# A change to a kernel

A Trainium2 kernel in raw Bass. Each change is traced through the code before it is run; then its result is given, and at the end why.

## The inputs

From the reference program:

~~~python
kernel_name = 'mk_gnn_ffn_d2_gnn_r8_4d6b20'
~~~

The reference program's inputs, by name, type and shape:

~~~text
x: float32 [1250, 512]
src: int32 [21250]
dst: int32 [21250]
L0_gnn_W: float32 [512, 512]
L0_gnn_b: float32 [512]
L0_gnn_gamma: float32 [512]
L0_gnn_beta: float32 [512]
L0_ffn_Wq: float32 [512, 1024]
L0_ffn_bq: float32 [1024]
L0_ffn_keys: float32 [8, 2, 256, 64]
L0_ffn_w_down: float32 [65536, 512]
L0_ffn_w_up: float32 [65536, 512]
L1_gnn_W: float32 [512, 512]
L1_gnn_b: float32 [512]
L1_ffn_W: float32 [8, 512, 512]
~~~

## The kernel

This version passes the check below. Parts that the changes do not touch are left out, as marked.

~~~python
from contextlib import ExitStack
import numpy as np
import concourse.bass as bass
from concourse import mybir
F32 = mybir.dt.float32
F16 = mybir.dt.float16
I32 = mybir.dt.int32
I16 = mybir.dt.int16
U32 = mybir.dt.uint32
ALU = mybir.AluOpType
ACT = mybir.ActivationFunctionType
AX = mybir.AxisListType
P = 128
N = 1250
D = 512
E = 21250
NT = -(-N // P)
NPAD = NT * P
LAST = N - (NT - 1) * P
FT = D // P
H = 8
NK = 256
HK = H * 8
EPS = 1e-5
BPS = 4
# ... lines 26 to 30 left out
CHUNKS = [(0, 512), (512, 512), (1024, N - 1024)]
CODE_CHUNKS = [(0, 512), (512, 512), (1024, NPAD - 1024)]
GS = 2
NG = HK // GS
# ... lines 35 to 44 left out
UNITS = [(f, c0, n) for c0, n in CHUNKS for f in range(FT)]
NU = len(UNITS)
class Places:
    def __init__(self, y_stats, y_inv, y_norm, y_copy, y_keep, queries, q_lag, scores, s_lag, m_lag, sums):
        self.y_stats, self.y_root, self.y_inv, self.y_norm, self.y_flip = y_stats, y_stats, y_inv, y_norm, y_norm
        self.y_copy, self.y_keep = y_copy, y_keep
        self.queries, self.q_copy = queries, [q + q_lag for q in queries]
        self.scores = scores
# ... lines 53 to 55 left out
        self.sums, self.best, self.place, self.codes = sums, sums + 1, sums + 2, sums + 3
        self.match, self.rows, self.index, self.exps, self.softmax = sums + 4, sums + 5, sums + 6, sums + 5, sums + 11
STEADY = Places(-36, -32, -32, -28, 2, [8 * c - 28 for c in range(4)], 4, [4 * h - 24 for h in range(H)], 4, 3, 13)
FIRST = Places(-6, -4, -3, -1, 1, [0, 2, 6, 8], 1, [2 * h + 2 for h in range(H)], 1, 1, 19)
# ... lines 60 to 65 left out
TWO_BANKS = (PAIRED - 1) * NU + 6
UNIT_MM, UNIT_ADD, WIDEN = {}, {}, {}
for p_ in range(PAIRED + 1):
    step_, add_ = (5, 6) if p_ < PAIRED - 1 else (3, 4) if p_ < PAIRED else (1, 3)
    for u_ in range(NU):
        m_ = (2 * p_ + 2) * NG + 17 + step_ * u_ if p_ < PAIRED else (NT - 1) * NG + 20 + u_
        UNIT_MM[m_], UNIT_ADD[m_ + add_] = p_ * NU + u_, p_ * NU + u_
        if u_ % FT == 0:
            WIDEN[m_ - min(step_, 3)] = 3 * p_ + u_ // FT
class Net:
    pass
def lay_out(nc, ctx, k):
    def sb(name, cols, dt=F32, rows=P):
        return ctx.enter_context(nc.sbuf_tensor(name, [rows, cols], dt))
# ... lines 80 to 83 left out
    k.outT = sb("outT", FT * NPAD)
# ... lines 85 to 87 left out
    k.qT = sb("qT", H // 2 * P)
    k.gt = sb("gt", D)
    k.h1bc = sb("h1bc", 2 * D)
    k.sca = sb("sca", 2 * NK)
    k.diag = sb("diag", DB * GS * P)
# ... lines 93 to 101 left out
    k.em = k.outT[0:NS, 0:2 * SPAN].bitcast(I32)
    k.emf = k.outT[0:NS, 2 * SPAN:4 * SPAN]
# ... lines 104 to 109 left out
    k.ohs = k.outT[:, :].bitcast(F16)
    k.ohb = k.diag[:, :].bitcast(F16)
    k.far = k.gt[:, :].bitcast(F16)
    k.dsum = k.yT[:, 0:2 * P]
    k.dg = k.outT[:, 0:NT * P]
    k.wq = k.qk[:, 0:4096]
# ... lines 116 to 122 stand in the diff
    k.upper = k.y[:, 0:P]
    k.ones1 = k.y[:, P:2 * P]
    k.xb = [k.x[:, r * NPAD:r * NPAD + ROW] for r in range(XR)]
    k.zT = [k.yT, k.gt]
    k.ident = sb("ident", P)
    k.eps = sb("eps", 1)
    k.thr = sb("thr", NT)
    k.thri = sb("thri", NT, I32)
    k.qcol = sb("qcol", 2, rows=NS)
    k.qcoli = sb("qcoli", 1, I32, rows=NS)
    k.lt = sb("lt", 2 * NT, rows=NT)
    k.iota8 = sb("iota8", 8)
    k.iota8h = sb("iota8h", 8, F16)
    k.iota8i = sb("iota8i", 8, I32)
    k.bins = sb("bins", BINS - 1)
    k.par = sb("par", 4 * FT + H)
    k.mm = sb("mm", 2, rows=NS)
    k.ov = k.big[0:NS, 2304:2304 + 4 * NT]
    k.lh = sb("lh", 4, rows=NT)
    k.row = sb("row", 3 * NT, rows=1)
    k.bnd = sb("bnd", 3 * NT, I32, rows=1)
# ... lines 144 to 147 left out
    k.degin = sb("degin", NT)
    k.deg = sb("deg", 3 * NT)
    k.dsq = sb("dsq", 3 * NT)
    k.dri = sb("dri", 3 * NT)
    k.comb = sb("comb", NT)
    k.bst = sb("bst", FT * 3 * 6)
# ... lines 154 to 159 stand in the diff
    k.hco = sb("hco", 2)
    k.yco = sb("yco", 4)
    k.top = sb("top", 2 * HK)
    k.topi = sb("topi", 2 * HK, U32)
    k.topf = sb("topf", 2 * HK, F16)
    k.best = sb("best", HK)
    k.pos = sb("pos", HK, U32)
    k.posab = sb("posab", 2 * HK, U32)
    k.posf = sb("posf", 2 * HK, F16)
    k.iab = sb("iab", 2 * HK)
    k.pick = sb("pick", 2 * H * 64)
    k.all = k.pick[:, 0:H * 64]
    k.sc = [k.sca[:, :], k.pick[:, H * 64:2 * H * 64]]
    k.pickh = k.pick[:, 0:H * 64].bitcast(F16)
    k.idx = [sb(f"idx{b}", HK, I32) for b in range(2)]
    k.sm = sb("sm", HK)
    k.ex = k.sm
    k.ssum = sb("ssum", 2 * H)
    k.prob = sb("prob", 2 * HK)
    k.inner = sb("inner", HK)
    def piece(at, n):
        return k.pick[:, at:at + n]
    k.gtb = piece(0, NT * (BINS - 1))
    k.mem = piece(80, NT)
    k.sel = piece(96, NT * BINS)
    k.rank = piece(176, NT * BINS)
    k.cnt = piece(256, (NT + 1) * BINS)
    k.cmp = piece(344, BINS * NT)
    k.tiles = piece(424, BINS)
    k.base = piece(432, BINS)
    k.lt8 = piece(440, BINS * BINS)
    k.posn = piece(504, NT)
    k.binf = piece(520, SLOTS)
    k.cmps = piece(544, SLOTS * BINS)
    k.iotas = piece(704, SLOTS)
    k.iotasi = piece(724, SLOTS).bitcast(I32)
    k.bini = piece(744, SLOTS).bitcast(I32)
    k.posi = piece(764, NT).bitcast(I32)
    k.ids = piece(774, NT).bitcast(I32)
    k.oid = [piece(784 + r, 1).bitcast(I32) for r in range(XR)]
    k.used = piece(790, 1)
    k.less = piece(791, 1)
    k.begun = piece(792, ROUNDS)
    k.fullf = piece(802, 1)
    k.rounds = piece(804, 2).bitcast(I32)
    k.last_full = piece(806, 1).bitcast(I32)
    def ps(name, cols, dt=F32):
        return ctx.enter_context(nc.psum_tensor(name, [P, cols], dt))
    k.acc = [ps(f"acc{s}", 3 * 512) for s in range(2)]
    k.tr = [ps(f"tr{s}", 512) for s in range(2)]
    banks = [k.acc[s][:, b * 512:(b + 1) * 512] for s in range(2) for b in range(3)]
    k.TK = [k.tr[0][:, :], k.tr[1][:, :]]
    k.YT = banks[1]
    k.G = [banks[0], banks[1]]
    k.ZB = banks[0:2]
    k.RK = banks[4:6]
    k.Q = banks[1]
    k.S = k.acc[1][:, 0:1024].rearrange("p (c n) -> p c n", c=2)
    k.slot = [k.big[:, s * 1024:(s + 1) * 1024] for s in range(16)]
    k.slot += [k.AT[:, NT * NPAD // 2 + s * 1024:NT * NPAD // 2 + (s + 1) * 1024] for s in range(RING * GS - 16)]
    k.few = k.AT[:, 0:NT * NPAD // 2].bitcast(I16)
# ... lines 221 to 226 stand in the diff
        k.nc = nc
        lay_out(nc, ctx, k)
        def sem(name):
            return ctx.enter_context(nc.semaphore(name))
        k.consts = sem("consts")
        k.stage_zero = sem("stage_zero")
# ... lines 233 to 237 left out
        k.par_in = sem("par_in")
# ... lines 239 to 268 left out
        k.dinvB_ready = sem("dinvB_ready")
        k.agg_ready = sem("agg_ready")
        k.aggT_done = sem("aggT_done")
        k.out_ready = sem("out_ready")
        k.outT_done = sem("outT_done")
        k.bnvar_ready = sem("bnvar_ready")
# ... lines 275 to 280 stand in the diff
        k.y_kept = sem("y_kept")
        k.sc_ready = sem("sc_ready")
        k.unlooped = sem("unlooped")
        k.few_ready = sem("few_ready")
        k.wide_ready = sem("wide_ready")
        k.g_ready = sem("g_ready")
        k.g_used = sem("g_used")
        k.tk_ready = sem("tk_ready")
        k.x1_done = sem("x1_done")
# ... lines 290 to 297 left out
        k.qT_done = sem("qT_done")
        k.s_ready = sem("s_ready")
        k.topk_done = sem("topk_done")
        k.idx_ready = sem("idx_ready")
        k.exp_in = sem("exp_in")
# ... lines 303 to 349 left out
def sync_program(sp, k):
# ... lines 351 to 360 left out
    sp.dma_start(k.x[0:LAST, (NT - 1) * D:NT * D], k.x_d[(NT - 1) * P:N, :]).then_inc(k.x_in, 16)
    sp.wait_ge(k.stage_zero, 1)
    zeros = k.zs_d.rearrange("(p t) c -> p (t c)", p=P)
    for c0 in range(0, SLOTS * ROW, 2 * NPAD):
        n = min(2 * NPAD, SLOTS * ROW - c0)
        sp.dma_start(zeros[:, c0:c0 + n], k.stage[:, 0:n]).then_inc(k.cleared, 16)
    sp.dma_start(k.w0.rearrange("p (f n) -> p f n", n=D),
                 k.w0t_d.rearrange("(f p) n -> p f n", p=P)).then_inc(k.w_in, 16)
    sp.dma_start(k.par[:, :], k.par_d).then_inc(k.par_in, 16)
    sp.dma_start(k.wq.rearrange("p (f n) -> p f n", n=H * P),
                 k.wq_d.rearrange("(f p) n -> p f n", p=P)).then_inc(k.wq_in, 16)
    sp.dma_start(k.keys, k.keys_d).then_inc(k.keys_in, 16)
    sp.wait_ge(k.grp_done, NT * NG + RING)
    sp.wait_ge(k.x2_done, NT)
    sp.dma_start(k.b1, k.b1_d.partition_broadcast(P)).then_inc(k.b1_in, 16)
    for f in range(FT):
# ... lines 377 to 395 left out
    for r in range(XR):
        sp.wait_ge(k.stored[r], landed[0 if r < XR // 2 else 1])
        sp.sem_inc(k.finished, 1)
def pool_program(pool, k):
    pool.memset(k.ei, NO_NODE).then_inc(k.edges_pre, 1)
    pool.memset(k.x[:, (NT - 1) * D:NT * D], 0.0).then_inc(k.xpad, 1)
    pool.memset(k.ident[:, :], 0.0)
# ... lines 403 to 405 left out
    pool.memset(k.eps[:, :], EPS)
# ... lines 407 to 411 left out
    pool.affine_select(out=k.ident[:, :], in_=k.ident[:, :], compare_op=ALU.not_equal, fill=1.0, base=0,
# ... lines 413 to 419 left out
    pool.tensor_copy(k.iota8h[:, :], k.iota8i[:, :])
    pool.drain()
    pool.tensor_scalar(k.qcol[:, 0:1], k.qcoli[:, :], -FAR, None, ALU.add)
    pool.tensor_scalar(k.qcol[:, 1:2], k.qcoli[:, :], 1.0, None, ALU.add)
    pool.tensor_scalar(k.bins[:, :], k.iota8[:, 0:BINS - 1], 0.5, -1.5, ALU.mult, ALU.add)
# ... lines 425 to 432 stand in the diff
            if n == 8:
                pool.wait_ge(k.few_ready, 1)
            for s in range(GS):
                j = g * GS + s
                pool.indirect_dma_start(
                    out=k.slot[r * GS + s], out_offset=None, in_=k.wdu_d,
                    in_offset=bass.IndirectOffsetOnAxis(ap=k.idx[i % 2][:, j:j + 1], axis=0),
# ... lines 440 to 452 left out
    for t in range(NT):
        tile_ = k.x[:, t * D:(t + 1) * D]
        pool.tensor_tensor(tile_, tile_, k.b1, ALU.add).then_inc(k.xb_ready, 1)
    pool.wait_ge(k.g_ready, (PAIRED + 2) * NU)
    pool.tensor_scalar(k.zxv[:, :, 2 * D:ROW], k.ids.unsqueeze(2), -1.0, ID0, ALU.mult, ALU.add)
# ... lines 458 to 463 left out
    def store(m, r):
        pool.wait_ge(k.x4_done, m + 3)
        pool.sem_inc(k.x4_seen, 1)
        pool.indirect_dma_start(out=k.out_d, out_offset=bass.IndirectOffsetOnAxis(ap=k.oid[r], axis=0),
                                in_=k.xb[r][:, D:2 * D], in_offset=None, bounds_check=N - 1,
# ... lines 469 to 478 left out
def act_program(act, k):
    copy = ACT.Copy
    act.wait_ge(k.consts, 1)
    act.wait_ge(k.edgeT_ready, 1)
    for c, table in enumerate((k.key, k.neg)):
        ins = act.activation(table.rearrange("p (q b) -> p b q", b=BPS),
                             k.tr[c][:, 0:BPS * NS].rearrange("p (b q) -> p b q", b=BPS), copy)
    ins.then_inc(k.edgeT_done, 1)
    act.wait_ge(k.row_ready, 1)
    act.activation(k.row[:, :], k.tr[0][0:1, 0:3 * NT], copy).then_inc(k.lh_ready, 1)
    def near(t, n, shift):
        q = k.nc.s_assert_within(act.snap(n + shift), 0, NS - 1,
                                 skip_runtime_bounds_check_because="first <= n < end, so lo <= q < hi <= NS")
        half = act.snap((n & 1) * (BPS * P))
        quarter = act.snap((n & 3) * (BPS * P))
        act.wait_ge(k.oh_used, n * BPS + BPS)
        for b in range(BPS):
            act.activation(k.far[:, bass.ds(half + b * P, P)], k.iota[:, NPAD + t * P:NPAD + (t + 1) * P], ACT.Abs,
                           bias=k.neg[:, bass.ds(q * BPS + b, 1)])
        act.drain()
        act.activation(k.ohb[:, bass.ds(quarter, BPS * P)], k.far[:, bass.ds(half, BPS * P)], ACT.Relu, bias=k.ones[:, 0:1],
                       scale=-1.0).then_inc(k.ohb_ready, 1)
    def keep_counts(t):
        at = k.AT[:, :].rearrange("p (j c) -> p j c", c=NPAD)
        act.wait_ge(k.acc_ready, t + 1)
        act.activation(at[:, :, t * P:(t + 1) * P], k.acc[t % 2][:, 0:NPAD].rearrange("p (j c) -> p j c", c=P),
                       copy).then_inc(k.at_done, 1)
# ... lines 506 to 515 left out
    def degree_roots(t0, t1, n):
        act.wait_ge(k.degs_ready, n)
        act.activation(k.dsq[:, 0:2 * NT].rearrange("p (c t) -> p c t", c=2)[:, :, t0:t1],
                       k.deg[:, 0:2 * NT].rearrange("p (c t) -> p c t", c=2)[:, :, t0:t1],
                       ACT.Sqrt).then_inc(k.degsq_ready, 1)
    act.wait_ge(k.stats0, 1)
    act.activation(k.rs[:, 0:NT], k.mv[:, NT:2 * NT], ACT.Sqrt, bias=k.eps[:, :]).then_inc(k.sd0_ready, 1)
# ... lines 523 to 527 left out
    act.activation(k.dinvB[:, 0:512], k.tr[0][:, :], copy)
    act.activation(k.dinvB[:, 512:1024], k.tr[1][:, :], copy).then_inc(k.dinvB_ready, 1)
    act.wait_ge(k.dinvB_psum, 2)
    act.activation(k.dinvB[:, 1024:NPAD], k.tr[0][:, 0:NPAD - 1024], copy).then_inc(k.dinvB_ready, 1)
    act.wait_ge(k.dego_ready, 1)
    act.activation(k.dsq[:, 2 * NT:3 * NT], k.deg[:, 2 * NT:3 * NT], ACT.Sqrt).then_inc(k.degosq_ready, 1)
    for t in range(NT):
        act.wait_ge(k.unlooped, t + 1)
        act.activation(k.few[:, t * NPAD:(t + 1) * NPAD] if t else k.few0, k.AT[:, t * NPAD:(t + 1) * NPAD], copy)
# ... lines 537 to 556 stand in the diff
    def x_root(i):
        act.wait_ge(k.xvar_ready, i + 1)
        act.activation(k.tsd[:, 1:2], k.tmv[:, 3:4], ACT.Sqrt, bias=k.eps[:, :]).then_inc(k.xsd_ready, 1)
    def copy_yT(i):
        act.wait_ge(k.yt_ready, i + 1)
        act.activation(k.yT[:, :], k.YT, copy).then_inc(k.yT_done, 1)
    def y_norm(i):
        act.wait_ge(k.yco_ready, i + 1)
        act.activation(k.y[:, :], k.x[:, i * D:(i + 1) * D], ACT.Identity, bias=k.yco[:, i % 2 * 2 + 1:i % 2 * 2 + 2],
                       scale=k.yco[:, i % 2 * 2:i % 2 * 2 + 1]).then_inc(k.y_ready, 1)
# ... lines 567 to 572 stand in the diff
        act.wait_ge(k.q_ready, 4 * i + c + 1)
        if 2 * c + i * H >= 4:
            act.wait_ge(k.s_ready, i * H + 2 * c - 2)
        for h in (2 * c, 2 * c + 1):
            act.activation(k.qT[:, (h % 4) * P:(h % 4 + 1) * P], k.Q[:, (h % 4) * P:(h % 4 + 1) * P], ACT.Identity,
                           bias=k.par[:, 4 * FT + h:4 * FT + h + 1]).then_inc(k.qT_done, 1)
    def copy_scores(i, h):
        act.wait_ge(k.s_ready, i * H + h + 1)
        if i * H + h >= 2:
            act.wait_ge(k.topk_done, i * H + h - 1)
        act.activation(k.sc[h % 2].rearrange("p (c n) -> p c n", c=2), k.S[:, :, 0:NK], copy).then_inc(k.sc_ready, 1)
    def widen(q):
        c0, n = CHUNKS[q % 3]
        if q >= 2:
            act.wait_ge(k.g_ready, (q - 1) * FT)
        for s, j in enumerate(UNIT_TILES[q // 3]):
            at = (q % 2) * 1024 + s * 512
            ins = act.activation(k.wide[:, at:at + n], k.few[:, j * NPAD + c0:j * NPAD + c0 + n], copy)
        ins.then_inc(k.wide_ready, 1)
    def x_norm(i):
# ... lines 593 to 595 left out
        act.activation(k.h1[i % 3], k.x[:, i * D:(i + 1) * D], ACT.Identity, bias=k.hco[:, 1:2],
                       scale=k.hco[:, 0:1]).then_inc(k.ht_ready, 1)
    def exps(i):
        act.wait_ge(k.exp_in, i + 1)
        act.activation(k.ex[:, :], k.sm[:, :], ACT.Exp).then_inc(k.exp_done, 1)
    def search_step(i, at, g):
        if g == at.y_root:
            y_root(i)
        if g == at.y_norm:
            y_norm(i)
        if g == at.y_copy:
            copy_yT(i)
        if g == at.y_keep:
            keep_y(i)
        if g in at.q_copy:
            copy_q(i, at.q_copy.index(g))
        if g in at.s_copy:
            copy_scores(i, at.s_copy.index(g))
        if g == at.exps:
            exps(i)
    def tile(i):
        for g in range(NG):
# ... lines 618 to 621 left out
            for j, at, place in at_search(i, g):
                search_step(j, at, place)
            n = i * NG + g
            if n in WIDEN:
                widen(WIDEN[n])
            act.wait_ge(k.inner_ready, n + 1)
            act.wait_ge(k.grp_done, n + 1 - DB + RING)
            for s in range(GS):
                j = g * GS + s
                c = (n % DB) * GS + s
# ... lines 632 to 642 stand in the diff
        tile(i)
    x_root(NT - 1)
    x_norm(NT - 1)
    for q in range(3 * PAIRED + 3, 3 * PAIRED + 6):
        widen(q)
    with act.Fori(0, NT) as t:
        act.wait_ge(k.var4_ready, t + 1)
        act.activation(k.rs[:, bass.ds(t, 1)], k.mv[:, bass.ds(t + NT, 1)], ACT.Sqrt,
                       bias=k.eps[:, :]).then_inc(k.sd4_ready, 1)
    def copy_zT(m, par):
        act.wait_ge(k.zt_ready, m + 1)
        act.activation(k.zT[par][:, :], k.ZB[par], copy).then_inc(k.zT_done, 1)
# ... lines 655 to 663 left out
def dve_program(dve, k):
# ... lines 665 to 668 left out
    dve.tensor_scalar(k.em, k.ei, P - 1, None, ALU.bitwise_and)
    dve.drain()
    dve.tensor_reduce(k.mm[:, 0:1], k.ef[:, 0:SPAN], AX.X, ALU.min)
    dve.tensor_reduce(k.mm[:, 1:2], k.ef[:, 0:SPAN], AX.X, ALU.max)
# ... lines 673 to 678 left out
    dve.tensor_scalar(b, k.thr[0:NS, :], float(P), k.mm[:, 0:1], ALU.add, ALU.is_gt)
    dve.drain()
    dve.tensor_tensor(a, a, b, ALU.mult)
    dve.drain()
    dve.tensor_scalar(low, a, k.qcol[:, 0:1], FAR, ALU.mult, ALU.add)
    dve.tensor_scalar(high, a, k.qcol[:, 1:2], None, ALU.mult)
# ... lines 685 to 689 left out
    dve.scalar_tensor_tensor(key, es, -float(NPAD), ed, ALU.add, ALU.add)
    dve.drain()
    dve.tensor_tensor(neg, md, ed, ALU.subtract)
    dve.tensor_tensor(key, key, ms, ALU.subtract)
# ... lines 694 to 697 left out
    lo, hi, ln, pos = (k.lh[:, c:c + 1] for c in range(4))
# ... lines 699 to 720 left out
        ins = dve.bn_aggr(mv[:, t, :], k.st[:, 6 * t:6 * t + 6])
    ins.then_inc(k.stats0, 1)
    dve.wait_ge(k.edgeT_done, 1)
    def marks(t, n, shift):
        q = k.nc.s_assert_within(dve.snap(n + shift), 0, NS - 1,
                                 skip_runtime_bounds_check_because="first <= n < end, so lo <= q < hi <= NS")
        half = dve.snap((n & 1) * (BPS * NPAD))
        for c in range(BPS):
            if c % 2 == 0:
                dve.wait_ge(k.oh_used, n * BPS + c + 2 + 2 * BPS)
            dve.tensor_scalar(k.ohs[:, bass.ds(half + c * NPAD, NPAD)], k.iota[:, t * P:t * P + NPAD], k.key[:, bass.ds(q * BPS + c, 1)], None,
                              ALU.is_equal).then_inc(k.oh_ready, 1)
    def sum_counts(t):
# ... lines 734 to 736 left out
        dve.tensor_reduce(k.dsum[:, (t % 2) * P:(t % 2 + 1) * P],
                          k.AT[:, :].rearrange("p (j c) -> p c j", c=NPAD)[:, t * P:(t + 1) * P, :],
                          AX.X, ALU.add).then_inc(k.dsum_ready, 1)
# ... lines 740 to 750 left out
    def degrees(t0, t1):
        def both(table):
            return table[:, 0:2 * NT].rearrange("p (c t) -> p c t", c=2)[:, :, t0:t1]
        dve.wait_ge(k.indeg_ready, t1)
        dve.tensor_scalar(k.deg[:, t0:t1], k.tr[1][:, t0:t1], 1.0, None, ALU.add)
        dve.tensor_scalar(k.deg[:, NT + t0:NT + t1], k.tr[1][:, t0:t1], 1.0, None, ALU.max)
        dve.drain().then_inc(k.degs_ready, 1)
        if t0 == 0:
            dve.wait_ge(k.sd0_ready, 1)
            dve.reciprocal(k.rs[:, NT:2 * NT], k.rs[:, 0:NT])
        dve.wait_ge(k.degsq_ready, 1 if t0 == 0 else 2)
        dve.reciprocal(both(k.dri), both(k.dsq))
        dve.drain()
        dve.tensor_tensor(k.comb[:, t0:t1], k.rs[:, NT + t0:NT + t1], k.dri[:, t0:t1], ALU.mult)
        dve.drain()
    def scaled_rows(t):
        loops = k.AT[:, t * NPAD + t * P:t * NPAD + (t + 1) * P]
        dve.tensor_tensor(loops, loops, k.ident[:, :], ALU.add)
        dve.tensor_scalar(k.h0[:, t * D:(t + 1) * D], k.x[:, t * D:(t + 1) * D], k.mv[:, t:t + 1],
                          k.comb[:, t:t + 1], ALU.subtract, ALU.mult)
# ... lines 771 to 779 left out
    dve.tensor_scalar(k.pq[:, 0:NT], k.rs[:, NT:2 * NT], 1.0, None, ALU.add)
    dve.tensor_tensor(k.pq[:, NT:2 * NT], k.rs[:, NT:2 * NT], k.mv[:, 0:NT], ALU.mult)
    for t in range(NT):
        dve.tensor_scalar(k.dg[:, t * P:(t + 1) * P], k.ident[:, :], k.dri[:, t:t + 1], None, ALU.mult)
    dve.drain().then_inc(k.dg_ready, 1)
    dve.tensor_reduce(k.degin[:, :], k.AT[:, :].rearrange("p (j c) -> p j c", c=NPAD), AX.X, ALU.add)
    dve.drain()
    dve.tensor_scalar(k.deg[:, 2 * NT:3 * NT], k.degin[:, :], -1.0, 1.0, ALU.add, ALU.max)
    dve.drain().then_inc(k.dego_ready, 1)
    for t in range(NT):
        tile = k.x[:, t * D:(t + 1) * D]
        dve.tensor_scalar(tile, tile, k.pq[:, t:t + 1], k.pq[:, NT + t:NT + t + 1], ALU.mult, ALU.subtract)
# ... lines 792 to 828 stand in the diff
        dve.bn_stats(k.tst[:, 0:6], k.x[:, i * D:(i + 1) * D])
        dve.drain()
        dve.bn_aggr(k.tmv[:, 0:4:2], k.tst[:, 0:6]).then_inc(k.yvar_ready, 1)
    def y_inv(i):
        dve.wait_ge(k.ysd_ready, i + 1)
        inv = k.yco[:, i % 2 * 2:i % 2 * 2 + 1]
        dve.reciprocal(inv, k.tsd[:, 0:1])
        dve.drain()
        dve.scalar_tensor_tensor(k.yco[:, i % 2 * 2 + 1:i % 2 * 2 + 2], k.tmv[:, 0:1], -1.0, inv, ALU.mult,
                                 ALU.mult).then_inc(k.yco_ready, 1)
    def x_add(i):
        dve.wait_ge(k.grp_done, i * NG + NG + RING)
        tile = k.x[:, i * D:(i + 1) * D]
        dve.tensor_tensor(tile, tile, k.O[i % 2], ALU.add).then_inc(k.x2_done, 1)
    def x_stats(i):
# ... lines 844 to 846 left out
        dve.bn_aggr(k.tmv[:, 1:4:2], k.tst[:, 6:12]).then_inc(k.xvar_ready, 1)
    def x_inv(i):
        dve.wait_ge(k.xsd_ready, i + 1)
        dve.reciprocal(k.tsd[:, 3:4], k.tsd[:, 1:2])
        dve.drain()
        dve.tensor_tensor(k.hco[:, 0:1], k.tsd[:, 3:4], k.dri[:, i + 2 * NT:i + 2 * NT + 1], ALU.mult)
        dve.drain()
        dve.scalar_tensor_tensor(k.hco[:, 1:2], k.tmv[:, 1:2], -1.0, k.hco[:, 0:1], ALU.mult,
                                 ALU.mult).then_inc(k.hco_ready, 1)
    def add_unit(n):
        f, c0, cols = UNITS[n % NU]
        piece = k.agg1[:, f * NPAD + c0:f * NPAD + c0 + cols]
        bank = k.G[n % 2 if n >= TWO_BANKS else 0][:, 0:cols]
        dve.wait_ge(k.g_ready, n + 1)
        if n < NU:
            dve.tensor_copy(piece, bank).then_inc(k.g_used, 1)
        else:
            dve.tensor_tensor(piece, piece, bank, ALU.add).then_inc(k.g_used, 1)
    def maxes(i, h):
        dve.wait_ge(k.sc_ready, i * H + h + 1)
        for c in range(2):
            dve.max(k.top[:, c * HK + h * 8:c * HK + h * 8 + 8], k.sc[h % 2][:, c * NK:(c + 1) * NK])
    def finds(i, h):
        dve.drain()
        for c in range(2):
            ins = dve.max_index(k.topi[:, c * HK + h * 8:c * HK + h * 8 + 8],
                                k.top[:, c * HK + h * 8:c * HK + h * 8 + 8], k.sc[h % 2][:, c * NK:(c + 1) * NK])
        ins.then_inc(k.topk_done, 1)
    def sums():
        dve.drain()
        shape = [P, H, 8, 8]
        t1 = k.top[:, 0:HK].rearrange("p (h a) -> p h a", h=H).unsqueeze(3).to_broadcast(shape)
        t2 = k.top[:, HK:2 * HK].rearrange("p (h b) -> p h b", h=H).unsqueeze(2).to_broadcast(shape)
        dve.tensor_tensor(k.all.rearrange("p (h a b) -> p h a b", h=H, a=8), t1, t2, ALU.add)
        dve.tensor_copy(k.topf[:, :], k.topi[:, :])
    def best():
# ... lines 883 to 889 left out
    def codes():
        dve.drain()
        best = k.best[:, :].rearrange("p (h a) -> p h a", a=8)
        dve.tensor_tensor(k.sm[:, :].rearrange("p (h a) -> p h a", a=8), best,
                          best[:, :, 0:1].to_broadcast([P, H, 8]), ALU.subtract).then_inc(k.exp_in, 1)
# ... lines 895 to 903 left out
    def rows():
# ... lines 905 to 908 left out
    def index(i):
# ... lines 910 to 912 left out
        dve.scalar_tensor_tensor(k.idx[i % 2][:, :], k.iab[:, 0:HK], float(NK), k.iab[:, HK:2 * HK],
                                 ALU.mult, ALU.add).then_inc(k.idx_ready, 1)
    def softmax(i):
        dve.wait_ge(k.exp_done, i + 1)
        ex = k.ex[:, :].rearrange("p (h a) -> p h a", a=8)
        dve.tensor_reduce(k.ssum[:, 0:H], ex, AX.X, ALU.add)
        dve.drain()
        dve.reciprocal(k.ssum[:, H:2 * H], k.ssum[:, 0:H])
        dve.drain()
        dve.tensor_tensor(k.prob[:, (i % 2) * HK:(i % 2 + 1) * HK].rearrange("p (h a) -> p h a", a=8), ex,
                          k.ssum[:, H:2 * H].unsqueeze(2).to_broadcast([P, H, 8]), ALU.mult)
        dve.drain()
    def search_step(i, at, g):
        if g == at.y_stats:
            y_stats(i)
        if g == at.y_inv:
            y_inv(i)
        if g in at.maxes:
            maxes(i, at.maxes.index(g))
        if g in at.finds:
            finds(i, at.finds.index(g))
        if g == at.sums:
            sums()
        if g == at.best:
            best()
        if g == at.place:
            place()
        if g == at.codes:
            codes()
        if g == at.match:
            match()
        if g == at.rows:
            rows()
        if g == at.index:
            index(i)
        if g == at.softmax:
            softmax(i)
    def tile(i):
        for g in range(NG):
            n = i * NG + g
# ... lines 953 to 960 left out
            for j, at, place_ in at_search(i, g):
                search_step(j, at, place_)
# ... lines 963 to 966 left out
            for s in range(GS):
                j = g * GS + s
                row = k.slot[r * GS + s][:, 0:D]
                ins = dve.tensor_tensor_reduce(
                    out=row, in0=row, in1=k.Y[i % 2],
# ... lines 972 to 981 stand in the diff
    for i in range(NT):
        tile(i)
    for n in range(NT * NG, NT * NG + 4):
        if n in UNIT_ADD:
            add_unit(UNIT_ADD[n])
# ... lines 987 to 992 left out
    def normed_row(t):
        dve.wait_ge(k.sd4_ready, t + 1)
        dve.reciprocal(k.rs[:, NT + t:NT + t + 1], k.rs[:, t:t + 1])
        dve.drain()
        dve.tensor_scalar(k.zx[t][:, 0:D], k.zx[t][:, D:2 * D], k.mv[:, t:t + 1], k.rs[:, NT + t:NT + t + 1],
                          ALU.subtract, ALU.mult)
    for t in range(NT):
        dve.wait_ge(k.g1_ready, t + 1)
        dve.wait_ge(k.xb_ready, t + 1)
        dve.scalar_tensor_tensor(k.zx[t][:, D:2 * D], k.tr[t % 2][:, :], k.dri[:, NT + t:NT + t + 1],
                                 k.x[:, t * D:(t + 1) * D], ALU.mult, ALU.add).then_inc(k.x3_done, 1)
# ... lines 1004 to 1007 left out
        else:
            dve.wait_ge(k.e_consts, 1)
            dve.tensor_tensor(k.lt8.rearrange("p (a b) -> p a b", a=BINS),
                              k.iota8[:, :].unsqueeze(1).to_broadcast([P, BINS, BINS]),
                              k.iota8[:, :].unsqueeze(2).to_broadcast([P, BINS, BINS]), ALU.is_lt)
        dve.drain()
        dve.bn_aggr(mv[:, t, :], k.st[:, 6 * t:6 * t + 6]).then_inc(k.var4_ready, 1)
# ... lines 1015 to 1017 left out
    dve.tensor_tensor(gtb, k.bins[:, :].unsqueeze(1).to_broadcast([P, NT, BINS - 1]),
                      k.zxv[:, :, 0:1].to_broadcast([P, NT, BINS - 1]), ALU.is_lt)
    dve.drain()
    dve.tensor_reduce(k.mem, gtb, AX.X, ALU.add)
    dve.drain()
    sel = k.sel.rearrange("p (t b) -> p t b", t=NT)
    dve.tensor_tensor(sel, k.iota8[:, :].unsqueeze(1).to_broadcast([P, NT, BINS]),
                      k.mem.unsqueeze(2).to_broadcast([P, NT, BINS]), ALU.is_equal).then_inc(k.sel_ready, 1)
# ... lines 1026 to 1028 left out
    for t in range(NT):
        dve.tensor_tensor(k.cnt[:, (t + 1) * BINS:(t + 2) * BINS], k.cnt[:, t * BINS:(t + 1) * BINS],
                          k.RK[1][:, t * BINS:(t + 1) * BINS], ALU.add)
# ... lines 1032 to 1077 left out
    dve.sem_inc(k.x4_done, 2)
# ... lines 1079 to 1086 left out
def pe_program(pe, k):
    ident = k.ident[:, :]
# ... lines 1089 to 1091 left out
        ins = pe.transpose(k.acc[0][0:NT, c * NS:(c + 1) * NS], k.ov[:, (2 + c) * NT:(3 + c) * NT],
                           k.ident[0:NS, 0:NS])
# ... lines 1094 to 1103 left out
    pe.matmul(k.tr[0][0:1, NT:3 * NT], k.lh[:, 2:3], k.lt[:, :], start=True, stop=True).then_inc(k.row_ready, 1)
    pe.wait_ge(k.bounds_ready, 2)
    pe.sem_inc(k.oh_used, 4 * BPS)
# ... lines 1107 to 1110 left out
    def counts(t):
        acc = k.acc[t % 2]
# ... lines 1113 to 1116 left out
        def step(n_step, begin):
            half = pe.snap((n_step & 1) * (BPS * NPAD))
            quarter = pe.snap((n_step & 3) * (BPS * P))
            pe.wait_ge(k.ohb_ready, n_step + 1)
            for b in range(BPS):
                pe.wait_ge(k.oh_ready, n_step * BPS + b + 1)
                for c0, n in CODE_CHUNKS:
                    ins = pe.matmul(acc[:, c0:c0 + n], k.ohb[:, bass.ds(quarter + b * P, P)],
                                    k.ohs[:, bass.ds(half + b * NPAD + c0, n)],
# ... lines 1126 to 1132 left out
        for c0, n in CODE_CHUNKS:
            ins = pe.matmul(acc[:, c0:c0 + 1], k.zero[:, 0:P], k.zero[:, 0:1], start=False, stop=True)
# ... lines 1135 to 1139 left out
    def piece(f, s, t, c0, n):
        return pe.matmul(k.acc[s][:, c0:c0 + n], k.h0[:, t * D + f * P:t * D + (f + 1) * P],
                         k.AT[:, t * NPAD + c0:t * NPAD + c0 + n], start=(t == 0), stop=(t == NT - 1))
    pe.wait_ge(k.at_done, NT - 1)
    for t in range(NT - 1):
        pe.wait_ge(k.h0_ready, t + 1)
        for c0, n in CHUNKS[0:2]:
            piece(0, 0, t, c0, n)
# ... lines 1148 to 1150 left out
    for t in range(NT - 1):
        piece(0, 0, t, *CHUNKS[2])
    pe.wait_ge(k.h0_ready, NT)
    for c0, n in CHUNKS:
        ins = piece(0, 0, NT - 1, c0, n)
    ins.then_inc(k.agg_ready, 1)
    pe.wait_ge(k.dg_ready, 1)
    for t in range(8):
        ins = pe.matmul(k.tr[t // 4][:, (t % 4) * P:(t % 4 + 1) * P], k.ones, k.dg[:, t * P:(t + 1) * P],
# ... lines 1160 to 1162 left out
    for t in range(8, NT):
        ins = pe.matmul(k.tr[0][:, (t - 8) * P:(t - 7) * P], k.ones, k.dg[:, t * P:(t + 1) * P],
                        start=True, stop=True)
    ins.then_inc(k.dinvB_psum, 1)
    for f in range(1, FT):
        if f >= 2:
            pe.wait_ge(k.aggT_done, f - 1)
# ... lines 1170 to 1196 stand in the diff
            ins = pe.transpose(k.YT[:, f * P:(f + 1) * P], k.y[:, f * P:(f + 1) * P], ident)
        ins.then_inc(k.yt_ready, 1)
    def queries(i, c):
        pe.wait_ge(k.yT_done, i + 1)
        if c:
            pe.wait_ge(k.qT_done, i * H + 2 * c)
        for h in (2 * c, 2 * c + 1):
            for f in range(FT):
                ins = pe.matmul(k.Q[:, (h % 4) * P:(h % 4 + 1) * P],
                                k.wq[:, f * H * P + h * P:f * H * P + (h + 1) * P],
                                k.yT[:, f * P:(f + 1) * P], start=(f == 0), stop=(f == FT - 1))
        ins.then_inc(k.q_ready, 1)
    def scores(i, h):
        pe.wait_ge(k.qT_done, i * H + h + 1)
        if i * H + h:
            pe.wait_ge(k.sc_ready, i * H + h)
        for c in range(2):
            half = slice(64 * c, 64 * c + 64)
            ins = pe.matmul(k.S[:, c, 0:NK], k.qT[half, (h % 4) * P:(h % 4 + 1) * P],
                            k.keys[half, h * NK:(h + 1) * NK], start=True, stop=True)
        ins.then_inc(k.s_ready, 1)
    def unit(n):
        f, c0, cols = UNITS[n % NU]
# ... lines 1220 to 1223 left out
        q = n // FT
        pe.wait_ge(k.wide_ready, q + 1)
        for s, j in enumerate(tiles):
# ... lines 1227 to 1230 left out
    def search_step(i, at, g):
        if g == at.y_flip:
            flip_y(i)
        if g in at.queries:
            queries(i, at.queries.index(g))
        if g in at.scores:
            scores(i, at.scores.index(g))
    def tile(i):
        for g in range(NG):
            for j, at, place in at_search(i, g):
                search_step(j, at, place)
            n = i * NG + g
# ... lines 1243 to 1245 left out
            for s in range(GS):
                row = k.slot[(n % RING) * GS + s][:, D:2 * D]
                c = ((n % DB) * GS + s) * P
                ins = pe.matmul(k.O[i % 2], k.diag[:, c:c + P], row,
                                start=(g == 0 and s == 0), stop=(g == NG - 1 and s == GS - 1))
            ins.then_inc(k.grp_done, 1)
# ... lines 1252 to 1261 stand in the diff
    for i in range(NT):
        tile(i)
    for u in range(NU):
        unit((PAIRED + 1) * NU + u)
    pe.wait_ge(k.g_used, (PAIRED + 2) * NU)
    pe.wait_ge(k.x2_done, NT)
    pe.wait_ge(k.w1_in, 16 * FT)
    for t in range(NT):
        if t >= 2:
            pe.wait_ge(k.x3_done, t - 1)
        for f in range(FT):
            ins = pe.matmul(k.tr[t % 2][:, :], k.agg1[:, f * NPAD + t * P:f * NPAD + (t + 1) * P],
                            k.w1[f], start=(f == 0), stop=(f == FT - 1))
# ... lines 1275 to 1281 left out
    def flip_z(m, r, use):
        pe.wait_ge(k.loaded[r], use * 16 + 16)
        for f in range(FT):
            ins = pe.transpose(k.ZB[r % 2][:, f * P:(f + 1) * P], k.xb[r][:, f * P:(f + 1) * P], ident)
        ins.then_inc(k.zt_ready, 1)
    def expert(m, r):
# ... lines 1288 to 1290 left out
        for f in range(FT):
            ins = pe.matmul(k.tr[r % 2][:, :], k.zT[r % 2][:, f * P:(f + 1) * P],
                            k.big[:, bass.ds(b * (FT * D) + f * D, D)], start=(f == 0), stop=(f == FT - 1))
# ... lines 1294 to 1337 left out
~~~

## The check

Each version is built for the chip and then run in the instruction-level simulator with its race detector on. The run must end, and the outputs must be finite and agree with the reference within bounds. A version can fail by a data race, a semaphore race, a deadlock, NaN or inf, wrong values, a read of memory that it has not written, or a refusal by the build. The simulator fills memory that was never written with NaN and refuses most reads of bytes that still belong to an earlier tile.

## Change 1, to the kernel above

~~~diff
--- before.py
+++ after.py
@@ -116,7 +116,6 @@
     k.keys = k.qk[:, 4096:6144]
     k.h1 = [k.gt[:, :], k.h1bc[:, 0:D], k.h1bc[:, D:2 * D]]
     k.agg1 = k.outT
-    k.gtt = [k.gt, k.diag]
     k.w1 = [k.qT[:, 0:D], k.sca[:, 0:D], k.diag[:, 0:D], k.diag[:, D:2 * D]]
     k.zx = [k.AT[:, t * ROW:(t + 1) * ROW] for t in range(NT)]
     k.zxv = k.AT[:, 0:NT * ROW].rearrange("p (t c) -> p t c", c=ROW)
@@ -154,6 +153,7 @@
     k.bmv = sb("bmv", 2 * FT)
     k.bsd = sb("bsd", FT)
     k.bsc = sb("bsc", 2 * FT)
+    k.bnm = sb("bnm", FT)
     k.tst = sb("tst", 12)
     k.tmv = sb("tmv", 4)
     k.tsd = sb("tsd", 4)
@@ -221,6 +221,8 @@
     k.few0 = k.wide[:, 0:NPAD // 2].bitcast(I16)
     k.Y = [banks[2], banks[5]]
     k.O = [k.tr[0][:, :], k.tr[1][:, :]]
+    k.early = [k.tr[0][:, :], k.tr[1][:, :], banks[2], banks[0]]
+    k.S1 = [banks[0][:, 0:NK], banks[5][:, 0:NK]]
 def program(nc, x_d, src_d, dst_d, w0t_d, par_d, wq_d, keys_d, wdu_d, w1_d, b1_d, we_d, out_d):
     k = Net()
     with ExitStack() as ctx:
@@ -275,6 +277,7 @@
         k.bnsd_ready = sem("bnsd_ready")
         k.bn_ready = sem("bn_ready")
         k.gelu_done = sem("gelu_done")
+        k.at_free = sem("at_free")
         k.ht_ready = sem("ht_ready")
         k.hco_ready = sem("hco_ready")
         k.yco_ready = sem("yco_ready")
@@ -425,8 +428,11 @@
     pool.drain().then_inc(k.consts, 1)
     pool.memset(k.stage, 0.0).then_inc(k.stage_zero, 1)
     for i in range(NT):
-        pool.wait_ge(k.idx_ready, i + 1)
         for g in range(NG):
+            if g == 0:
+                pool.wait_ge(k.idx_ready, i + 2 if i else 1)
+            if i == 0 and g == NG // 2:
+                pool.wait_ge(k.idx_ready, 2)
             n = i * NG + g
             r = n % RING
             pool.wait_ge(k.grp_done, n + 1)
@@ -537,20 +543,26 @@
         act.drain()
     act.activation(k.few[:, 0:NPAD], k.few0, copy).then_inc(k.few_ready, 1)
     act.wait_ge(k.par_in, 16)
-    for o in range(FT):
-        act.wait_ge(k.out_ready, o + 1)
-        act.activation(k.outT[:, o * NPAD:o * NPAD + N], k.acc[o % 2][:, 0:N], ACT.Identity,
-                       bias=k.par[:, o:o + 1]).then_inc(k.outT_done, 1)
-    act.wait_ge(k.bnvar_ready, 1)
-    act.activation(k.bsd[:, :], k.bmv[:, FT:2 * FT], ACT.Sqrt, bias=k.eps[:, :]).then_inc(k.bnsd_ready, 1)
-    act.wait_ge(k.bn_ready, 1)
-    def gelu(i, par):
-        if i > 1:
-            act.wait_ge(k.tk_ready, i - 1)
-        for o in range(FT):
-            ins = act.activation(k.gtt[par][:, o * P:(o + 1) * P], k.outT[:, o * NPAD + i * P:o * NPAD + (i + 1) * P],
-                                 ACT.Gelu, bias=k.bsc[:, FT + o:FT + o + 1], scale=k.bsc[:, o:o + 1])
-        ins.then_inc(k.gelu_done, 1)
+    def out_row(o):
+        for c, (c0, n) in enumerate(CHUNKS):
+            act.wait_ge(k.out_ready, 3 * o + c + 1)
+            act.activation(k.outT[:, o * NPAD + c0:o * NPAD + c0 + n], k.acc[o % 2][:, c0:c0 + n], ACT.Identity,
+                           bias=k.par[:, o:o + 1]).then_inc(k.outT_done, 1)
+        act.wait_ge(k.bnvar_ready, o + 1)
+        act.activation(k.bsd[:, o:o + 1], k.bmv[:, FT + o:FT + o + 1], ACT.Sqrt,
+                       bias=k.eps[:, :]).then_inc(k.bnsd_ready, 1)
+        act.wait_ge(k.bn_ready, o + 1)
+    def gelu(o, i0, i1):
+        piece = k.outT[:, o * NPAD + i0 * P:o * NPAD + i1 * P]
+        act.activation(piece, piece, ACT.Gelu, bias=k.bsc[:, FT + o:FT + o + 1],
+                       scale=k.bsc[:, o:o + 1]).then_inc(k.gelu_done, 1)
+    for o in range(FT - 1):
+        out_row(o)
+        gelu(o, 0, NT)
+    out_row(FT - 1)
+    gelu(FT - 1, 0, 1)
+    gelu(FT - 1, 1, 4)
+    gelu(FT - 1, 4, NT)
     def y_root(i):
         act.wait_ge(k.yvar_ready, i + 1)
         act.activation(k.tsd[:, 0:1], k.tmv[:, 2:3], ACT.Sqrt, bias=k.eps[:, :]).then_inc(k.ysd_ready, 1)
@@ -567,6 +579,10 @@
     def keep_y(i):
         if i >= 2:
             act.wait_ge(k.inner_ready, (i - 1) * NG)
+        elif i:
+            act.wait_ge(k.topk_done, H)
+        else:
+            act.wait_ge(k.x1_done, 4)
         act.activation(k.Y[i % 2], k.x[:, i * D:(i + 1) * D], ACT.Identity, bias=k.yco[:, i % 2 * 2 + 1:i % 2 * 2 + 2],
                        scale=k.yco[:, i % 2 * 2:i % 2 * 2 + 1]).then_inc(k.y_kept, 1)
     def copy_q(i, c):
@@ -632,11 +648,19 @@
                 ins = act.activation(k.diag[:, c * P:(c + 1) * P], k.ident[:, :], ACT.Relu,
                                      scale=k.inner[:, j:j + 1])
             ins.then_inc(k.diag_ready, 1)
-    gelu(0, 0)
-    for g in range(FIRST.y_root, FIRST.exps + 1):
-        search_step(0, FIRST, g)
-    for i in range(1, NT):
-        gelu(i, i % 2)
+    def first_scores(h):
+        act.wait_ge(k.s_ready, h + 1)
+        if h >= 4:
+            act.wait_ge(k.topk_done, h - 3)
+        act.activation(k.sc[h // 2 % 2].rearrange("p (c n) -> p c n", c=2), k.S[:, :, 0:NK], copy).then_inc(k.sc_ready, 1)
+    y_root(0)
+    y_norm(0)
+    copy_yT(0)
+    for c in range(4):
+        copy_q(0, c)
+        first_scores(2 * c)
+    keep_y(0)
+    exps(0)
     for g in range(FIRST.y_root, 0):
         search_step(1, FIRST, g)
     for i in range(NT):
@@ -792,37 +816,45 @@
     dve.wait_ge(k.degosq_ready, 1)
     dve.reciprocal(k.dri[:, 2 * NT:3 * NT], k.dsq[:, 2 * NT:3 * NT])
     dve.wait_ge(k.dinvB_ready, 2)
-    for f in range(FT):
+    def scaled_sums(f):
         dve.wait_ge(k.agg_ready, f + 1)
         dve.tensor_tensor(k.aggT[:, f * NPAD:f * NPAD + N], k.acc[f % 2][:, 0:N], k.dinvB[:, 0:N],
                           ALU.mult).then_inc(k.aggT_done, 1)
-    for t in range(NT):
+    def unloop(t):
+        if t < NT - 1:
+            dve.wait_ge(k.at_free, t + 1)
         loops = k.AT[:, t * NPAD + t * P:t * NPAD + (t + 1) * P]
         dve.tensor_tensor(loops, loops, k.ident[:, :], ALU.subtract).then_inc(k.unlooped, 1)
+    for f in range(FT - 1):
+        scaled_sums(f)
+    for t in range(NT - 1):
+        unloop(t)
+    scaled_sums(FT - 1)
+    unloop(NT - 1)
     dve.memset(k.outT[:, :].rearrange("p (o c) -> p o c", c=NPAD)[:, :, N:NPAD], 0.0)
     bmv = k.bmv[:, :].rearrange("p (c o) -> p o c", c=2)
+    dve.wait_ge(k.par_in, 16)
     for o in range(FT):
-        dve.wait_ge(k.outT_done, o + 1)
         for c, (c0, n) in enumerate(CHUNKS):
+            dve.wait_ge(k.outT_done, 3 * o + c + 1)
             dve.bn_stats(k.bst[:, (o * 3 + c) * 6:(o * 3 + c + 1) * 6], k.outT[:, o * NPAD + c0:o * NPAD + c0 + n])
         dve.drain()
-        dve.bn_aggr(bmv[:, o, :], k.bst[:, o * 18:(o + 1) * 18])
-    dve.drain().then_inc(k.bnvar_ready, 1)
-    dve.wait_ge(k.bnsd_ready, 1)
-    dve.reciprocal(k.bsd[:, :], k.bsd[:, :])
-    dve.wait_ge(k.par_in, 16)
-    dve.drain()
-    dve.tensor_tensor(k.bsc[:, 0:FT], k.bsd[:, :], k.par[:, FT:2 * FT], ALU.mult)
-    dve.drain()
-    dve.tensor_tensor(k.bsc[:, FT:2 * FT], k.bsc[:, 0:FT], k.bmv[:, 0:FT], ALU.mult)
-    dve.drain()
-    dve.tensor_tensor(k.bsc[:, FT:2 * FT], k.par[:, 2 * FT:3 * FT], k.bsc[:, FT:2 * FT], ALU.subtract)
-    dve.drain().then_inc(k.bn_ready, 1)
-    def add_gelu(i, par):
+        dve.bn_aggr(bmv[:, o, :], k.bst[:, o * 18:(o + 1) * 18]).then_inc(k.bnvar_ready, 1)
+        dve.drain()
+        dve.tensor_scalar(k.bnm[:, o:o + 1], k.bmv[:, o:o + 1], -1.0, None, ALU.mult)
+        dve.wait_ge(k.bnsd_ready, o + 1)
+        dve.reciprocal(k.bsd[:, o:o + 1], k.bsd[:, o:o + 1])
+        dve.drain()
+        dve.tensor_tensor(k.bsc[:, o:o + 1], k.bsd[:, o:o + 1], k.par[:, FT + o:FT + o + 1], ALU.mult)
+        dve.drain()
+        dve.scalar_tensor_tensor(k.bsc[:, FT + o:FT + o + 1], k.bnm[:, o:o + 1], k.bsc[:, o:o + 1],
+                                 k.par[:, 2 * FT + o:2 * FT + o + 1], ALU.mult, ALU.add)
+        dve.drain().then_inc(k.bn_ready, 1)
+    def add_gelu(i):
         dve.wait_ge(k.tk_ready, i + 1)
         tile = k.x[:, i * D:(i + 1) * D]
-        dve.tensor_tensor(tile, tile, k.TK[par], ALU.add).then_inc(k.x1_done, 1)
-    add_gelu(0, 0)
+        dve.tensor_tensor(tile, tile, k.early[i] if i < 4 else k.TK[i % 2], ALU.add).then_inc(k.x1_done, 1)
+    add_gelu(0)
     dve.memset(k.tmv[:, :], 1.0)
     dve.drain()
     def y_stats(i):
@@ -972,10 +1004,81 @@
                     scale=k.prob[:, (i % 2) * HK + j:(i % 2) * HK + j + 1], scalar=0.0, op0=ALU.mult, op1=ALU.add,
                     accum_out=k.inner[:, j:j + 1])
             ins.then_inc(k.inner_ready, 1)
-    for g in range(FIRST.y_stats, FIRST.softmax + 1):
-        search_step(0, FIRST, g)
-    for i in range(1, NT):
-        add_gelu(i, i % 2)
+    def first_pair(h):
+        dve.wait_ge(k.sc_ready, h // 2 + 1)
+        both = k.sc[h // 2 % 2]
+        for c in range(2):
+            dve.max(k.top[:, c * HK + h * 8:c * HK + h * 8 + 8], both[:, c * NK:(c + 1) * NK])
+        dve.drain()
+        for c in range(2):
+            ins = dve.max_index(k.topi[:, c * HK + h * 8:c * HK + h * 8 + 8],
+                                k.top[:, c * HK + h * 8:c * HK + h * 8 + 8], both[:, c * NK:(c + 1) * NK])
+        ins.then_inc(k.topk_done, 1)
+        h = h + 1
+        dve.wait_ge(k.s_ready, h + 1)
+        for c in range(2):
+            dve.max(k.top[:, c * HK + h * 8:c * HK + h * 8 + 8], k.S1[c])
+        dve.drain()
+        for c in range(2):
+            ins = dve.max_index(k.topi[:, c * HK + h * 8:c * HK + h * 8 + 8],
+                                k.top[:, c * HK + h * 8:c * HK + h * 8 + 8], k.S1[c])
+        ins.then_inc(k.topk_done, 1)
+    def first_half(b):
+        hh = H // 2
+        at, n = b * hh * 8, hh * 8
+        heads = slice(at, at + n)
+        dve.drain()
+        shape = [P, hh, 8, 8]
+        every = k.all[:, b * hh * 64:(b + 1) * hh * 64]
+        t1 = k.top[:, at:at + n].rearrange("p (h a) -> p h a", h=hh).unsqueeze(3).to_broadcast(shape)
+        t2 = k.top[:, HK + at:HK + at + n].rearrange("p (h b) -> p h b", h=hh).unsqueeze(2).to_broadcast(shape)
+        dve.tensor_tensor(every.rearrange("p (h a b) -> p h a b", h=hh, a=8), t1, t2, ALU.add)
+        rows_of = k.topf[:, 2 * at:2 * (at + n)]
+        dve.tensor_copy(rows_of.rearrange("p (c j) -> p c j", c=2),
+                        k.topi[:, :].rearrange("p (c j) -> p c j", c=2)[:, :, heads])
+        dve.drain()
+        for h in range(b * hh, (b + 1) * hh):
+            dve.max(k.best[:, h * 8:h * 8 + 8], k.all[:, h * 64:(h + 1) * 64])
+        dve.drain()
+        for h in range(b * hh, (b + 1) * hh):
+            dve.max_index(k.pos[:, h * 8:h * 8 + 8], k.best[:, h * 8:h * 8 + 8], k.all[:, h * 64:(h + 1) * 64])
+        dve.drain()
+        places = slice(2 * at, 2 * (at + n))
+        dve.tensor_scalar(k.posab[:, 2 * at:2 * at + n], k.pos[:, heads], 3, None, ALU.logical_shift_right)
+        dve.tensor_scalar(k.posab[:, 2 * at + n:2 * (at + n)], k.pos[:, heads], 7, None, ALU.bitwise_and)
+        dve.drain()
+        dve.tensor_copy(k.posf[:, places], k.posab[:, places])
+        dve.drain()
+        marked = k.pickh[:, 8 * 2 * at:8 * 2 * (at + n)]
+        dve.tensor_tensor(marked.rearrange("p (j a) -> p j a", a=8),
+                          k.posf[:, places].unsqueeze(2).to_broadcast([P, 2 * n, 8]),
+                          k.iota8h[:, :].unsqueeze(1).to_broadcast([P, 2 * n, 8]), ALU.is_equal)
+        dve.drain()
+        marked4 = marked.rearrange("p (h j a) -> p h j a", h=2 * hh, a=8)
+        dve.tensor_tensor(marked4, marked4, rows_of.rearrange("p (h a) -> p h a", a=8).unsqueeze(2)
+                          .to_broadcast([P, 2 * hh, 8, 8]), ALU.mult)
+        dve.drain()
+        dve.tensor_reduce(k.iab[:, places], marked.rearrange("p (j a) -> p j a", a=8), AX.X, ALU.add)
+        dve.drain()
+        dve.scalar_tensor_tensor(k.idx[0][:, heads], k.iab[:, 2 * at:2 * at + n], float(NK),
+                                 k.iab[:, 2 * at + n:2 * (at + n)], ALU.mult, ALU.add).then_inc(k.idx_ready, 1)
+    y_stats(0)
+    y_inv(0)
+    for i in range(1, 4):
+        add_gelu(i)
+    first_pair(0)
+    first_pair(2)
+    first_half(0)
+    first_pair(4)
+    first_pair(6)
+    first_half(1)
+    sums_of = k.best[:, :].rearrange("p (h a) -> p h a", a=8)
+    dve.tensor_tensor(k.sm[:, :].rearrange("p (h a) -> p h a", a=8), sums_of,
+                      sums_of[:, :, 0:1].to_broadcast([P, H, 8]), ALU.subtract).then_inc(k.exp_in, 1)
+    dve.sem_inc(k.sc_ready, H // 2)
+    softmax(0)
+    for i in range(4, NT):
+        add_gelu(i)
     dve.drain()
     for g in range(FIRST.y_stats, 0):
         search_step(1, FIRST, g)
@@ -1170,27 +1273,34 @@
         for t in range(NT):
             for c0, n in CHUNKS:
                 ins = piece(f, f % 2, t, c0, n)
-        ins.then_inc(k.agg_ready, 1)
+            if f == FT - 1 and t < NT - 1:
+                ins.then_inc(k.at_free, 1)
+        if f < FT - 1:
+            ins.then_inc(k.agg_ready, 1)
+    ins.then_inc(k.agg_ready, 1)
     pe.wait_ge(k.w_in, 16)
     for o in range(FT):
         pe.wait_ge(k.aggT_done, FT - 1 if o == 0 else FT)
         if o >= 2:
-            pe.wait_ge(k.outT_done, o - 1)
+            pe.wait_ge(k.outT_done, 3 * (o - 1))
         for f in range(FT):
             if f == FT - 1:
                 pe.wait_ge(k.aggT_done, FT)
             for c0, n in CHUNKS:
                 ins = pe.matmul(k.acc[o % 2][:, c0:c0 + n], k.w0[:, f * D + o * P:f * D + (o + 1) * P],
                                 k.aggT[:, f * NPAD + c0:f * NPAD + c0 + n], start=(f == 0), stop=(f == FT - 1))
-        ins.then_inc(k.out_ready, 1)
-    def flip_gelu(i, par):
-        pe.wait_ge(k.gelu_done, i + 1)
-        if i > 1:
-            pe.wait_ge(k.x1_done, i - 1)
-        for o in range(FT):
-            ins = pe.transpose(k.TK[par][:, o * P:(o + 1) * P], k.gtt[par][:, o * P:(o + 1) * P], ident)
-        ins.then_inc(k.tk_ready, 1)
-    flip_gelu(0, 0)
+                if f == FT - 1:
+                    ins.then_inc(k.out_ready, 1)
+    def flip_gelu(i, bank, rows):
+        for o in rows:
+            ins = pe.transpose(bank[:, o * P:(o + 1) * P], k.outT[:, o * NPAD + i * P:o * NPAD + (i + 1) * P], ident)
+        return ins
+    pe.wait_ge(k.gelu_done, FT - 1)
+    for i in range(4):
+        flip_gelu(i, k.early[i], range(FT - 1))
+    for i in range(4):
+        pe.wait_ge(k.gelu_done, FT + 1 if i else FT)
+        flip_gelu(i, k.early[i], range(FT - 1, FT)).then_inc(k.tk_ready, 1)
     def flip_y(i):
         pe.wait_ge(k.y_ready, i + 1)
         for f in range(FT):
@@ -1252,10 +1362,28 @@
     pe.wait_ge(k.wq_in, 16)
     pe.wait_ge(k.keys_in, 16)
     pe.sem_inc(k.grp_done, RING)
-    for g in range(FIRST.y_flip, FIRST.scores[-1] + 1):
-        search_step(0, FIRST, g)
-    for i in range(1, NT):
-        flip_gelu(i, i % 2)
+    def first_scores(h):
+        pe.wait_ge(k.qT_done, h + 1)
+        if h == 1:
+            pe.wait_ge(k.x1_done, 4)
+        elif h % 2:
+            pe.wait_ge(k.topk_done, h - 1)
+        elif h:
+            pe.wait_ge(k.sc_ready, h // 2)
+        for c in range(2):
+            half = slice(64 * c, 64 * c + 64)
+            ins = pe.matmul(k.S1[c] if h % 2 else k.S[:, c, 0:NK], k.qT[half, (h % 4) * P:(h % 4 + 1) * P],
+                            k.keys[half, h * NK:(h + 1) * NK], start=True, stop=True)
+        ins.then_inc(k.s_ready, 1)
+    flip_y(0)
+    for c in range(4):
+        queries(0, c)
+        first_scores(2 * c)
+        first_scores(2 * c + 1)
+    pe.wait_ge(k.gelu_done, FT + 2)
+    for i in range(4, NT):
+        pe.wait_ge(k.x1_done, max(i - 1, 4))
+        flip_gelu(i, k.TK[i % 2], range(FT)).then_inc(k.tk_ready, 1)
     pe.wait_ge(k.x1_done, NT)
     for g in range(FIRST.y_flip, 0):
         search_step(1, FIRST, g)
~~~

### Trace

1. The diff, in order.
- Layout: `gtt` goes. `bnm` (4 columns) arrives. `early` = tr0, tr1, banks[2], banks[0]. `S1` = 256 columns of banks[0] and of banks[5]. Semaphore `at_free` arrives.
- Pool: waits on `idx_ready` at 1, then 2 halfway through tile 0, then i+2.
- ACT: output rows per chunk, batch-norm per row, in-place gelu on `outT`, new waits in `keep_y`, new first search.
- DVE: `unloop` mixed with `scaled_sums`, batch-norm per row, `first_pair`, `first_half`, `sem_inc(k.sc_ready, H // 2)`.
- PE: `at_free`, `out_ready` per chunk, transposes straight from `outT`, `first_scores`.

2. Can `unloop` or the int16 narrowing touch AT while PE still reads it? In the last pass PE raises `at_free` after tile t, for t = 0..8. DVE `unloop(t)` waits for t+1. ACT then waits `unlooped` t+1; at t=1 it reads AT tile 1 and writes f32 columns 640..1279, inside tile 0, which PE has left. At t=9 it writes 5760..6399, inside tile 4. `unloop(9)` follows `scaled_sums(3)`, which waits `agg_ready` 4, raised by the last matmul. The middle trip t=4 writes 2560..3199 in tile 2, also left by then.

3. Does this order deadlock? PE at f=3 needs `aggT_done` 2, which `scaled_sums(1)` gives before any `unloop`. DVE's nine waits then need only PE progress. PE waits on no `unlooped`. It closes. `few0` lies in `wide`, now written during the last pass; the definition of `wide` is left out, so overlap with `h0` or `dinvB` cannot be judged.

4. Output rows. `out_ready` rises once per chunk at f=3, so 12 times; ACT waits 3o+c+1. Chunk c is its own bank, so ACT reads one bank while PE writes the next. For o=2 PE waits `outT_done` 3, all of row 0; for o=3 it waits 6. The accumulators acc[0] and acc[1] are not rewritten early.

5. Batch-norm for row o: DVE waits `outT_done` 3o+c+1, then `bn_aggr` raises `bnvar_ready` o+1. ACT writes `bsd[o]` and raises `bnsd_ready`. DVE inverts it, drains, forms scale, drains, then bias = bnm*scale + par, and drains into `bn_ready`. `bnm` is written before the reciprocal, and the drain after that covers it. The sign agrees with the old par minus scale*mean. The padding columns 1250..1279 are zeroed by DVE before `bn_ready` 1, so gelu over 1280 columns reads written bytes. Only then does ACT overwrite row o, after the statistics were read.

6. `gelu_done`: three whole rows, then three pieces, total 6. PE waits 3 for rows 0..2, 4 for tile 0, 5 for tiles 1..3, 6 for tiles 4..9. Banks[2] and banks[0] were acc[0], holding row 2; `gelu_done` 3 follows ACT's copy of row 2. ACT still reads acc[1] for row 3, which is other banks. The tr banks were last read by ACT for `dinvB`, earlier in its FIFO. DVE reads `early[i]` only after `tk_ready` i+1, whose transposes finish that bank.

7. First scores, PSUM. S is banks[3] and banks[4]; S1 is banks[0] and banks[5]; Q and YT are banks[1]. For h=0 PE waits `qT_done` 1, after ACT's row-3 copy, so acc[1] is free. For h=1 it waits `x1_done` 4, so early[3] in banks[0] has been read. For h=2 it waits `sc_ready` 1; h=3 `topk_done` 2; h=4 `sc_ready` 2; h=5 `topk_done` 4; h=6 `sc_ready` 3; h=7 `topk_done` 6. Each is the last reader of the target. The Trainium skill's PSUM page forbids two engines in one bank and quadrant at once; ACT reads 3 and 4 while DVE reads 0 and 5. `max_index` takes one PSUM input, `top` being SBUF, within the rule of that page.

8. Could PE, ACT and DVE wait in a circle here? DVE runs `add_gelu` 1..3 before `first_pair(0)`, and `tk_ready` 4 precedes `flip_y(0)` on PE. ACT `first_scores(0)` needs only `s_ready` 1. `copy_q(0,2)` waits `s_ready` 2 and `copy_q(0,3)` waits 4; PE issues those scores before queries 2 and 3. No circle.

9. Staging buffers: h=0,2,4,6 use sc 0,1,0,1. ACT at h=4 waits `topk_done` 1 and at h=6 waits 3, the counts after heads 0 and 2. The upper half of `pick` does not overlap `all` in columns 0..511.

10. `sc_ready` is raised 4 times by ACT and by 4 from DVE. Can a wait be met by either? DVE waited for 4 in `first_pair(6)` before its increment, and PE's largest early wait, 3, precedes score 6 and so that fourth ACT increment. Tile 1's first PE wait is 8 = 4+4, and its first DVE wait is 9. This is ordered.

11. `first_half`: n=32. For b=0, `topf[0:64]` holds 32 rows of codebook 0 then 32 of codebook 1; `posab` and `iab` use the same order. For b=1 the span is 64..127. `marked` is fp16 0..511 or 512..1023, f32 columns 0..255 or 256..511, the same part as `every`, already searched and drained. The result goes to `idx[0][:, 0:32]`, then 32..63. Each dependent DVE pair has a drain between. The exponent input reads `best`, whose writer is several drains behind.

12. Pool: j = 2g, so g=16 starts at column 32, exactly the second half, after `idx_ready` 2. Tile 1 waits 3, raised by `index(1)`; tile 9 waits 11 = 2+9. Pool reads one half while DVE writes the other, on disjoint columns.

13. After the search PE flips tile 4 and 5 at `x1_done` 4; tr0 and tr1 were read at counts 1 and 2. Tile 6 waits 5, after `add_gelu(4)`; tile 9 waits 8. Since DVE adds tile 4 after `first_pair(6)`, PE also learns that S1 is free before units reuse banks[0].

14. `keep_y(0)` fills banks[2] after `x1_done` 4, behind early[2]. `keep_y(1)` fills banks[5] after `topk_done` 8, the last S1 read. `outT` becomes `agg1` only in `add_unit`, behind PE's units, which follow all transposes.

15. Forecast: the riskiest new access is the S1 score in banks[0], lately the bank of `early[3]`; `pe.wait_ge(k.x1_done, 4)` closes it, and `topk_done` closes its later reuse. No printed line shows a fault; the unseen placing of `wide` is the residual doubt. A pass is expected.

Verdict before the run: it passes the check (chance of passing: 84 in 100).

### Result

The version passed the check. It also gave the right result on a Trainium2 chip.

## Why change 1 passed

A near version failed with a semaphore race:

~~~text
SemaphoreRace: PE (I-13988) increments semaphore 147:at_free from 9 to 10 and is not ordered after DVE (I-8348)'s wait for it >= 1, which can be met by PE (I-13960) (incremented it to 1) and also by this update: on hardware the wait may pass after either.
~~~

From that version to this one:

~~~diff
--- before.py
+++ after.py
@@ -822,5 +822,6 @@
                           ALU.mult).then_inc(k.aggT_done, 1)
     def unloop(t):
-        dve.wait_ge(k.at_free, t + 1)
+        if t < NT - 1:
+            dve.wait_ge(k.at_free, t + 1)
         loops = k.AT[:, t * NPAD + t * P:t * NPAD + (t + 1) * P]
         dve.tensor_tensor(loops, loops, k.ident[:, :], ALU.subtract).then_inc(k.unlooped, 1)
@@ -1278,5 +1279,4 @@
             ins.then_inc(k.agg_ready, 1)
     ins.then_inc(k.agg_ready, 1)
-    pe.sem_inc(k.at_free, 1)
     pe.wait_ge(k.w_in, 16)
     for o in range(FT):
~~~

The easiest place to break was the handover of `AT` from PE to DVE. `unloop(t)` subtracts the identity from tile t while PE is still running its last pass, f=3. In this version `at_free` reaches 9, and every increment sits on a matmul, the last of tiles 0 to 8. Tile 9 uses no count: `unloop(NT - 1)` follows `scaled_sums(FT - 1)`, whose `agg_ready` wait for 4 is met by the last matmul of tile 9.

The near version made the tenth count with `pe.sem_inc(k.at_free, 1)`. The message says that the step from 9 to 10 is not ordered after DVE's wait for 1, which either update can meet. PE (I-13988) is that `sem_inc`, for the nine matmul increments make only the counts 1 to 9; nothing makes PE wait for DVE there. The rule behind the message: an increment that can meet an earlier wait must be ordered after that wait or after the increments that the wait counted.

The Trainium skill's PSUM page gives the mechanism: a sequencer instruction waits only for earlier ones to be dispatched, while an increment attached to a matmul fires on completion. The tenth count could therefore come early and release a wait one tile too soon. The near version on a chip: not run. This version gave the right result there.

The trace in hindsight. Step 2 decided it: it closed tiles 0 to 8 by `at_free` and tile 9 by `agg_ready` 4, the lines in which the near version differs. It did not say that the increments sit on the matmuls, and step 15 named the score in banks[0] as riskiest, a place the near version's message does not touch. Step 10 made the kindred check for `dve.sem_inc(k.sc_ready, H // 2)` correctly: DVE waits for 4 first, and PE's wait for 3 precedes score 6. Step 3 left open where `wide` lies, its definition being left out; the pass settles that doubt for the simulator, and the right result on the chip shows no harm there.

To carry over. When a buffer is handed over early by a count, check that no increment that stands for a finished read can fire before the read is complete, as one attached to the engine instruction that finishes the read or to a drain behind it cannot, and that no later standalone `sem_inc` on that queue can meet an earlier wait unless it is ordered after that wait or after the increments that the wait counted.
